# A change to a kernel

A Trainium2 kernel in raw Bass. Each change is traced through the code before it is run; then its result is given, and at the end why.

## The inputs

From the reference program:

~~~python
kernel_name = 'mk_gnn_resnorm_d1_gnn_r8_fbd0d4'
_drawn_inputs = setup_inputs
def setup_inputs(seed: int=0):
    np.random.seed(seed)
    _w = jnp.asarray
    def _rec_inputs():
        import jax
        import jax.numpy as jnp
        _gk = jax.random.key(seed)
        x = -0.0002117 + 1 * jax.random.normal(jax.random.fold_in(_gk, 1), (1250, 1024), jnp.float32)
        src = jax.random.randint(jax.random.fold_in(_gk, 2), (40000,), 0, 1250, jnp.int32)
        dst = jnp.minimum((1250 * jax.random.uniform(jax.random.fold_in(_gk, 3), (40000,)) ** 2.0).astype(jnp.int32), 9999)
        _o = jnp.argsort(dst, stable=True)
        src = src[_o]
        dst = dst[_o]
        return (x, src, dst)
    x, src, dst = _rec_inputs()
    def _L0_gnn_setup():
        import jax, jax.numpy as jnp
        import numpy as np
        N_NODES = 3125
        N_EDGES = 50000
        D = 1024
        def _sage_layer(h, edge_src, edge_dst, deg_inv, W_self, W_neigh, b):
            msg = h[edge_src]
            agg = jax.ops.segment_sum(msg, edge_dst, num_segments=h.shape[0])
            mean = agg * deg_inv[:, None]
            return h @ W_self + mean @ W_neigh + b
        key = jax.random.key(seed)
        ks = jax.random.split(key, 8)
        s = 1.0 / np.sqrt(D)
        return {'x': jax.random.normal(ks[0], (N_NODES, D), dtype=jnp.float32), 'edge_src': jax.random.randint(ks[1], (N_EDGES,), 0, N_NODES, dtype=jnp.int32), 'edge_dst': jax.random.randint(ks[2], (N_EDGES,), 0, N_NODES, dtype=jnp.int32), 'W_self0': jax.random.normal(ks[3], (D, D), dtype=jnp.float32) * s, 'W_neigh0': jax.random.normal(ks[4], (D, D), dtype=jnp.float32) * s, 'b0': jnp.zeros((D,), dtype=jnp.float32), 'W_self1': jax.random.normal(ks[5], (D, D), dtype=jnp.float32) * s, 'W_neigh1': jax.random.normal(ks[6], (D, D), dtype=jnp.float32) * s, 'b1': jnp.zeros((D,), dtype=jnp.float32)}
    _L0_gnn_all = _L0_gnn_setup()
    _L0_gnn_in = {k: v for k, v in _L0_gnn_all.items() if k in ('W_self0', 'W_neigh0', 'b0', 'W_self1', 'W_neigh1', 'b1')}
    del _L0_gnn_all
    return {'x': x, 'src': src, 'dst': dst, 'L0_gnn_W_self0': _L0_gnn_in['W_self0'], 'L0_gnn_W_neigh0': _L0_gnn_in['W_neigh0'], 'L0_gnn_b0': _L0_gnn_in['b0'], 'L0_gnn_W_self1': _L0_gnn_in['W_self1'], 'L0_gnn_W_neigh1': _L0_gnn_in['W_neigh1'], 'L0_gnn_b1': _L0_gnn_in['b1']}
def setup_inputs(seed=0):
    import zlib
    import numpy as np
    out = dict(_drawn_inputs(seed))
    spreads = {'L0_gnn_b0': (0.0, 0.1), 'L0_gnn_b1': (0.0, 0.1)}
    factors = {}
    for name, (base, spread) in spreads.items():
        noise = np.random.default_rng([zlib.crc32(name.encode()), seed]).standard_normal(out[name].shape)
        drawn = base * np.exp(spread * noise) if base else spread * noise
        out[name] = jnp.asarray(drawn.astype(out[name].dtype))
    for name, factor in factors.items():
        out[name] = (out[name] * factor).astype(out[name].dtype)
    return out
~~~

## The kernel

This version passes the check below. Parts that the changes do not touch are left out, as marked.

~~~python
from contextlib import ExitStack
import concourse.bass as bass
from concourse import mybir
ALU = mybir.AluOpType
ACT = mybir.ActivationFunctionType
AX = mybir.AxisListType
F32 = mybir.dt.float32
F16 = mybir.dt.float16
I32 = mybir.dt.int32
U16 = mybir.dt.uint16
RMAX = bass.bass_isa.ReduceOp.max
P = 128
WIN = 24
CK = 2
GR = 2
RING = 4
HOT = 8
LOT = 8
def gnn_kernel(nc, x, src, dst, Wn0, Ws0, b0, Wn1, Ws1, b1, out):
    N, D = x.shape
    E = src.shape[0]
    TP = 128
    EP = 125
    JT = -(-N // TP)
    NP = JT * TP
    LAST = N - (JT - 1) * TP
    KT = D // P
    HD = D // 2
    GE = CK * EP
    NG = E // GE
    NWIN = -(-N // WIN)
    NPAD = NP
    HN = JT * WIN
    assert TP == P and NWIN * WIN <= NPAD and D == P * KT and E == GE * NG and HD <= 512 and HN <= 512
    CH = [420, 420, N - 840]
    CO = [0, 420, 840]
    CD = [420, 420, NP - 840]
    DEG = (6, 7, 2)
    SELF = (4, 5, 3)
    BLK = JT * P
    RE = GR * GE
    NR = NG // GR
    GT = 8
    EARLY = HOT
    IT = JT // 2
    KEPT = KT - 1
    WIDE = (JT - 2, JT - 1)
    FIRST = EARLY + GT * (JT + len(WIDE))
    SAME = 7
    assert GT == KT == HOT == LOT and FIRST + GT * KEPT == NG and NR * RE == E
    def groups_of(t):
        if not isinstance(t, int) or t < WIDE[0]:
            return EARLY + GT * t, GT
        return EARLY + GT * t + GT * (t - WIDE[0]), 2 * GT
    assert SAME * GE + 2 * (GE - 1) <= 2048 + GE
    with ExitStack() as ctx:
        def sb(name, shape, dt):
            return ctx.enter_context(nc.sbuf_tensor(name, shape, dt))
        def sem(name):
            return ctx.enter_context(nc.semaphore(name))
        xz = sb("xz", [P, 2 * JT * D], F16)
        zh = sb("zh", [P, KT + 1, 2, BLK], F16)
        wn = sb("wn", [P, KT + 1, 2, D], F16)
        ws = sb("ws", [P, KT + 1, 2, D], F16)
        A = sb("A", [P, JT, NPAD], U16)
        scratch = sb("scratch", [P, 5120], F16)
        lohot = sb("lohot", [P, HOT, CK, P], F16)
        table = sb("table", [P, 5, GR * CK, NR], F32)
        basebc = sb("basebc", [P, NG], F32)
        base_i = sb("base_i", [1, NG], I32)
        iota_lo = sb("iota_lo", [P, P], F16)
        iota_q = sb("iota_q", [P, HN], F16)
        ident = sb("ident", [P, P], F32)
# ... lines 74 to 76 left out
        b0c = sb("b0c", [P, KT], F32)
        b0h = sb("b0h", [P, KT], F32)
        mx = sb("mx", [P, 5 * KT + 16], F32)
        hmx = sb("hmx", [P, 3 * KT], F32)
        S = sb("S", [P, 64], F32)
        nwin_i = sb("nwin_i", [1, 2], I32)
        SG = sb("SG", [P, 2, GR], F32)
# ... lines 84 to 87 left out
        ps = ctx.enter_context(nc.psum_tensor("ps", [P, 8, 512], F32))
# ... lines 89 to 94 left out
        AF = A[:].bitcast(F16)
        A32 = A[:].bitcast(I32)
        QH = HOT * CK * HN
# ... lines 98 to 114 left out
        obuf = [wnf[0:TP, 5 + i, :] for i in range(2)]
        def raw(w, k, n=1):
            return w[:, k + 1:k + 1 + n].rearrange("p k h d -> p k (h d)").bitcast(F32)
        rounded = scratch[0:TP, 0:NPAD]
        left = scratch[0:TP, NPAD:2 * NPAD]
        rest = nc.dram_tensor("rest", [TP, JT, NPAD], F16).ap()
        slices = lohot[0:TP].rearrange("p s c n -> p (s c n)")[:, 0:2 * CD[2]].rearrange("p (i n) -> p i n", i=2)
        def bank(b, n=2):
            return ps[:, b:b + n, :].rearrange("p b c -> p (b c)")
        col = {}
        def c(name, rows=P):
            i = col.setdefault(name, len(col))
            assert i < 64, name
            return S[0:rows, i:i + 1]
# ... lines 129 to 132 left out
        wn0_in = [sem(f"wn0_in{k}") for k in range(KT // 2)]
        w_in = {n: sem(f"{n}_in") for n in ("ws0", "wn1", "ws1")}
        b0_in = sem("b0_in")
# ... lines 136 to 143 left out
        edges_diag = sem("edges_diag")
        edges_spread = sem("edges_spread")
        table_ready = sem("table_ready")
        onehots_made = sem("onehots_made")
        counts_ready = sem("counts_ready")
        counts_copied = sem("counts_copied")
        counts_added = sem("counts_added")
        self_summed = sem("self_summed")
        self_kept = sem("self_kept")
        cs_ready = sem("cs_ready")
        passed = sem("passed")
        sums_done = sem("sums_done")
        win_step = sem("win_step")
        max_done = sem("max_done")
        maxes_ready = sem("maxes_ready")
        max_spread = sem("max_spread")
        scale_ready = sem("scale_ready")
        panel_ready = sem("panel_ready")
        high_ready = sem("high_ready")
# ... lines 163 to 187 left out
        o_ready = [sem(f"o_ready{h}") for h in range(2)]
        o_stored = [sem(f"o_stored{i}") for i in range(2)]
        rest_made = sem("rest_made")
        rest_step = sem("rest_step")
        rest_stored = sem("rest_stored")
        rest_in = [sem(f"rest_in{i}") for i in range(2)]
        rest_used = sem("rest_used")
        block = ctx.enter_context(nc.Block())
        WN = {"wn0": (wn, ws, Wn0), "ws0": (ws, ws, Ws0), "wn1": (ws, ws, Wn1), "ws1": (wn, wn, Ws1)}
        ORDER = ["x", "b0", "wn0", "ws0", "wn1", "h", "ws1"]
        SPLIT = ["wn0", "ws0", "wn1", "ws1"]
        MC = {"x": 0} | {n: JT + KT * m for m, n in enumerate(SPLIT)}
        def load_weights(eng, name):
            _, buf, dram = WN[name]
            d = dram.rearrange("(k p) d -> p k d", p=P)
            for k in range(0, KT, 2):
                landed = wn0_in[k // 2] if name == "wn0" else w_in[name]
                eng.dma_start(raw(buf, k, 2), d[:, k:k + 2, :]).then_inc(landed, 16)
        def low_part(eng, name, k):
            n = SPLIT.index(name)
            eng.wait_ge(w_high, n * KT + k + 1)
            w, wr, _ = WN[name]
            eng.scalar_tensor_tensor(w[:, bass.ds(k, 1), 1, :].rearrange("p k d -> p (k d)"),
                                     wr[:, bass.ds(k + 1, 1)].rearrange("p k h d -> p (k h d)").bitcast(F32),
                                     c("s_" + name),
                                     w[:, bass.ds(k, 1), 0, :].rearrange("p k d -> p (k d)"),
                                     ALU.mult, ALU.subtract).then_inc(w_low, 1)
        UNITS, TILES = 3, 3 + 3 * KT
        def load_slices(eng, turn, start, width):
            for j in range(JT):
                if not (isinstance(turn, int) and turn == 0 and j < 2):
                    eng.wait_ge(rest_used, JT * turn + j - 1)
                eng.dma_start(slices[:, j % 2, 0:width], rest[:, j, bass.ds(start, width)]).then_inc(rest_in[j % 2], 16)
        def slice_in(eng, turn, j):
            eng.wait_ge(rest_in[j % 2], 16 * (turn * (JT // 2) + j // 2 + 1))
            return slices[:, j % 2]
        def apart(eng):
            eng.sem_inc(passed, 1)
        @block.sync
        def _(sp):
            sp.dma_start(eraw[:, 0, :], dst.rearrange("(g e) -> g e", e=RE)).then_inc(edges_in, 16)
            sp.dma_start(eraw[:, 1, :], src.rearrange("(g e) -> g e", e=RE)).then_inc(edges_in, 16)
            for j in range(JT):
                rows = min(TP, N - j * TP)
# ... lines 232 to 234 left out
            load_weights(sp, "wn0")
            sp.dma_start(b0c[:], b0.rearrange("(f p) -> p f", p=P), allow_slow_non_contiguous=True).then_inc(b0_in, 16)
            sp.wait_ge(w_low, KT)
            load_weights(sp, "ws0")
# ... lines 239 to 254 left out
            sp.wait_ge(panel_ready, 3 * JT)
            sp.dma_start(b1bc, b1.rearrange("(a d) -> a d", a=1).to_broadcast([TP, D])).then_inc(b1_in, 16)
            def load_row(i, r, first=False):
                if not first:
                    sp.wait_ge(y_part, 2 * i + r - 1)
                rows = LAST if isinstance(i, int) and 2 * i + r == JT - 1 else TP
                sp.dma_start(xres[r][0:rows], x[bass.ds((2 * i + r) * TP, rows), :]).then_inc(x_again[r], 16)
            def store_row(i, r):
                for h in (1, 0):
                    half = slice(h * HD, (h + 1) * HD)
                    sp.wait_ge(o_ready[h], 2 * i + r + 1)
                    apart(sp)
                    rows = LAST if isinstance(i, int) and 2 * i + r == JT - 1 else TP
                    sp.dma_start(out[bass.ds((2 * i + r) * TP, rows), half], obuf[r][0:rows, half]).then_inc(o_stored[r], 16)
            def tile_slices(t):
                with sp.If(nwin > 1):
                    load_slices(sp, TILES + t, t * TP, TP)
# ... lines 272 to 286 left out
            for r in range(2):
                sp.wait_ge(o_stored[r], 32 * IT)
        @block.gpsimd
        def _(pool):
            own = [0]
            def link(ins):
                own[0] += 1
                ins.then_inc(pool_step, 1)
                pool.wait_ge(pool_step, own[0])
# ... lines 296 to 300 left out
            pool.iota(iota_lo[:], [[1, P]], base=0, channel_multiplier=0,
                      allow_small_or_imprecise_dtypes=True).then_inc(consts_ready, 1)
            pool.iota(iota_q[:], [[1, HN]], base=0, channel_multiplier=0,
                      allow_small_or_imprecise_dtypes=True).then_inc(consts_ready, 1)
            pool.memset(A32, 0).then_inc(A_zeroed, 1)
            pool.wait_ge(table_ready, 1)
            nwin = pool.value_load(nwin_i[0:1, 0:1], min_val=1, max_val=NWIN)
            def add(s, r, first, base):
                if not first:
                    pool.wait_ge(counts_added, s)
                pool.wait_ge(counts_copied, s + 1)
                apart(pool)
                a = A32[0:TP, :, bass.ds(base, WIN // 2)]
                pool.tensor_tensor(a, a, stage32[0:TP, r], ALU.add).then_inc(counts_added, 1)
            def adds(i):
                _, bases = nc.values_load_multi_w_load_instructions(
                    base_i[0:1, bass.ds(LOT * i, LOT)], engines=[pool.engine], min_val=0,
                    max_val=(NPAD - WIN) // 2, skip_runtime_bounds_check_because="clamped where it is computed")
                for r in range(LOT):
                    add(LOT * i + r, r % RING, isinstance(i, int) and i == 0 and r == 0, bases[r])
            def low_ws0(k, step):
                v = ws[:, bass.ds(k + 1, 1)].rearrange("p k h d -> p (k h d)").bitcast(F32)
                if step == 0:
                    pool.wait_ge(w_high, KT + k + 1)
                    pool.tensor_tensor(v, v, c("s_ws0").to_broadcast([P, 1, D]), ALU.mult).then_inc(ws0_scaled, 1)
                else:
                    pool.wait_ge(ws0_scaled, k + 1)
                    pool.tensor_tensor(ws[:, bass.ds(k, 1), 1, :].rearrange("p k d -> p (k d)"), v,
                                       ws[:, bass.ds(k, 1), 0, :].rearrange("p k d -> p (k d)"),
                                       ALU.subtract).then_inc(w_low, 1)
            def spread(n):
                pool.wait_ge(maxes_ready, n + 1)
                pool.partition_all_reduce(c("all" + ORDER[n]), c("max" + ORDER[n]), P, RMAX).then_inc(max_spread, 1)
            spread(0)
            pool.wait_ge(A_zeroed, 1)
            adds(0)
            spread(1)
            spread(2)
            with pool.Fori(1, 4) as i:
                adds(i)
            spread(3)
            adds(4)
            pool.wait_ge(scale_ready, 3)
            with pool.Fori(4, JT - 3) as t:
                adds(t + 1)
                for m in range(2):
                    low_ws0(t - 4, m)
            with pool.Fori(JT - 2, NG // LOT) as i:
                adds(i)
            with pool.If(nwin > 1):
# ... lines 351 to 360 left out
            def residual(i):
                for r in range(2):
                    pool.wait_ge(x_again[r], 16 * (i + 1))
                    pool.tensor_tensor(xres[r], xres[r], b1bc, ALU.add).then_inc(xb_ready, 1)
            with pool.Fori(0, IT) as i:
                residual(i)
        @block.tensor
        def _(pe):
# ... lines 369 to 375 left out
            pe.wait_ge(edges_diag, 1)
            pe.matmul(ps[:, 5, 0:2 * NG], ones[0:NR, :], eb.rearrange("p a g h -> p (a g h)"), start=True,
                      stop=True).then_inc(edges_spread, 1)
            def count(s, r, slot, banks):
                pe.wait_ge(onehots_made, s + 1)
                if not (isinstance(s, int) and s < banks):
                    pe.wait_ge(counts_copied, s - banks + 1)
                for k in range(CK):
                    ins = pe.matmul(ps[0:TP, 8 - banks + r, 0:HN], lohot[0:EP, slot, k, :],
                                    qhot[0:EP, slot, k, :],
                                    start=(k == 0), stop=(k == CK - 1))
                ins.then_inc(counts_ready, 1)
            for j in range(JT):
                pe.wait_ge(x_in[j], 16)
                if j == 2:
                    pe.wait_ge(table_ready, 1)
                if j >= 3:
                    pe.wait_ge(panel_out, j - 2)
                for k in range(KT):
                    b, o = divmod(k * P, 512)
                    ins = pe.transpose(ps[:, 2 * (j % 3) + b, o:o + TP], xraw[0:TP, j, k * P:(k + 1) * P],
                                       ident[0:TP, 0:TP])
                ins.then_inc(panel_ready, 1)
                if j == 2:
                    for s in range(EARLY):
                        count(s, s % 2, s % HOT, 2)
            def panel(i, r, lhs, w, layer):
                t = 2 * i + r
                pe.wait_ge(panel_out, (1 + layer) * JT + t - 1)
                if layer == 1 and isinstance(t, int) and t == 1:
                    pe.wait_ge(pre_ready, 3 * KT)
                s0, n = groups_of(t)
                for k in range(KT):
                    if layer == 0:
                        for g in range(k * n // KT, (k + 1) * n // KT):
                            count(s0 + g, g % RING, g % HOT, RING)
                        if isinstance(i, int) and t == 0:
                            pe.wait_ge(w_low, k + 1)
                    elif isinstance(i, int) and t == 0:
                        pe.wait_ge(h_low, 3 * (k + 1))
                    for a, bs in ((0, (0, 1)), (1, (0,))):
                        for b in bs:
                            for half in range(2):
                                ins = pe.matmul(ps[0:TP, 2 * r + half, :], lhs(a, k, t),
                                                w[:, k, b, half * HD:(half + 1) * HD],
                                                start=(k == 0 and a == 0 and b == 0),
                                                stop=(k == KT - 1 and a == 1))
                ins.then_inc(panel_ready, 1)
            def node_tiles(lhs, w, layer):
                for r in range(2):
                    panel(0, r, lhs, w, layer)
                with pe.Fori(1, IT - 1 + layer) as i:
                    for r in range(2):
                        panel(i, r, lhs, w, layer)
                if layer == 0:
                    for r in range(2):
                        panel(IT - 1, r, lhs, w, layer)
            pe.wait_ge(table_ready, 1)
            nwin = pe.value_load(nwin_i[0:1, 0:1], min_val=1, max_val=NWIN)
            pe.wait_ge(panel_out, JT)
            node_tiles(lambda a, k, t: xT[a][:, k, bass.ds(t * TP, TP)], wn, 0)
            def self_part(f, n, b, counts=None):
                for k in range(KT):
                    if counts is not None and (KT * n + k) % 3 == 0:
                        g = (KT * n + k) // 3
                        count(counts + g, g % RING, g % HOT, RING)
                    if isinstance(f, int) and f == 1 and n == 0:
                        pe.wait_ge(w_low, KT + k + 1)
                    for a, h in ((0, 0), (0, 1), (1, 0)):
                        ins = pe.matmul(ps[:, b, 0:CH[n]], ws[:, k, a, bass.ds(f * P, P)],
                                        xT[h][:, k, CO[n]:CO[n] + CH[n]],
                                        start=(k == 0 and a == 0 and h == 0), stop=(k == KT - 1 and a == 1))
                ins.then_inc(self_summed, 1)
# ... lines 449 to 456 left out
            with pe.If(nwin > 1):
                with pe.Fori(1, nwin) as w:
                    with pe.Fori(0, NG // HOT) as i:
                        for r in range(HOT):
                            count(w * NG + HOT * i + r, r % RING, r, RING)
            pe.wait_ge(counts_copied, nwin * NG)
            for n in range(3):
                self_part(0, n, SELF[n])
# ... lines 465 to 479 left out
            def neighbours(with_rest):
                for n in range(3):
                    if DEG[n] < 3:
                        pe.wait_ge(self_kept, 3 * KEPT)
                    for j in range(JT):
                        if with_rest:
# ... lines 486 to 545 left out
            def tiles(with_rest):
                tile(0, 0, True, with_rest)
                tile(0, 1, True, with_rest)
                with pe.Fori(1, IT) as i:
                    for r in range(2):
                        tile(i, r, False, with_rest)
# ... lines 552 to 556 left out
        def _(act):
            def take(s, r, banks):
                act.wait_ge(counts_ready, s + 1)
                if not (isinstance(s, int) and s < RING):
                    act.wait_ge(counts_added, s - RING + 1)
                act.activation(stage[0:TP, r], ps[0:TP, 8 - banks + r % banks, 0:HN].rearrange("p (j w) -> p j w", j=JT),
                               ACT.Copy).then_inc(counts_copied, 1)
            act.wait_ge(consts_ready, 2)
            for j in range(JT):
                act.wait_ge(x_in[j], 16)
                act.activation(unread[0:TP], xraw[0:TP, j, :], ACT.Abs,
                               accum_out=mx[0:TP, j:j + 1]).then_inc(sums_done, 1)
                act.wait_ge(sums_done, j + 1)
            for s in range(4):
                take(s, s % RING, 2)
            act.wait_ge(scale_ready, 1)
            for j in range(JT):
                act.wait_ge(panel_ready, j + 1)
                act.activation(xT[0][:, :, j * TP:(j + 1) * TP],
                               bank(2 * (j % 3)).rearrange("p (k n) -> p k n", n=P)[:, :, 0:TP],
                               ACT.Copy, scale=c("s_x")).then_inc(high_ready, 1)
                for s in {0: (4, 5), 1: (6,), 2: (7,)}.get(j, ()):
                    take(s, s % RING, 2)
                for k in {1: (0,), 2: (1,), 3: (2,), 4: (3,), 5: (4,), 6: (5, 6), 7: (7,)}.get(j, ()):
                    act.wait_ge(wn0_in[k // 2], 16)
                    act.activation(wn[:, KT, 0, :], raw(ws, k).rearrange("p k d -> p (k d)"), ACT.Abs,
                                   accum_out=mx[:, MC["wn0"] + k:MC["wn0"] + k + 1]).then_inc(sums_done, 1)
                    act.wait_ge(sums_done, JT + k + 1)
            def split(name, k):
                n = SPLIT.index(name)
                if name != "wn0":
                    act.wait_ge(w_low, n * KT + k)
                w, wr, _ = WN[name]
                act.activation(w[:, bass.ds(k, 1), 0, :].rearrange("p k d -> p (k d)"),
                               wr[:, bass.ds(k + 1, 1)].rearrange("p k h d -> p (k h d)").bitcast(F32),
                               ACT.Copy, scale=c("s_" + name)).then_inc(w_high, 1)
            def z0out(a, t):
                return zh[0:TP, 1:KT + 1, a, bass.ds(t * P, P)]
            def row_sums(k):
                act.wait_ge(w_in["ws0"], 16 * KT // 2)
                act.activation(wn[:, KT, 0, :], raw(ws, k).rearrange("p k d -> p (k d)"), ACT.Abs,
                               accum_out=mx[:, MC["ws0"] + k:MC["ws0"] + k + 1]).then_inc(sums_done, 1)
                act.wait_ge(sums_done, JT + KT + k + 1)
            def panels(i, layer, splits=None, sums=False):
                for r in range(2):
                    t = 2 * i + r
                    s0, n = groups_of(t)
                    for g in range(n if layer == 0 else GT):
                        if layer == 0 and isinstance(t, int) and t == 0:
                            for k in range(0 if g == 0 else g + 1, min(g + 2, KT)):
                                split("wn0", k)
                        if layer == 0:
                            take(s0 + g, g % RING, RING)
                        if splits == "ws0":
                            if isinstance(t, int) and t == JT - 1:
                                if g in (3, 4, 5):
                                    split(splits, KT - 6 + g)
                            elif g == 6:
                                split(splits, t - 4)
                        elif splits and g in (1, 5):
                            split(splits, 4 * i - 8 + 2 * r + g // 4)
                        if sums and g < (3 if r else 5):
                            row_sums(5 * r + g)
                    act.wait_ge(panel_ready, (1 + layer) * JT + t + 1)
                    p = bank(2 * r)[0:TP]
                    if layer == 0:
                        act.activation(z0out(0, t), p.rearrange("p (f c) -> p f c", f=KT), ACT.Copy,
                                       scale=2.0 ** -13).then_inc(high_ready, 1)
                    else:
                        act.activation(z1[0][:, bass.ds(t, 1), :].rearrange("p j d -> p (j d)"), p, ACT.Copy,
                                       scale=c("s_z1", TP)).then_inc(high_ready, 1)
            act.wait_ge(scale_ready, 2)
            panels(0, 0)
            panels(1, 0, sums=True)
            act.wait_ge(scale_ready, 3)
            with act.Fori(2, 4) as i:
                panels(i, 0, "ws0")
            panels(4, 0, "ws0")
            act.wait_ge(cs_ready, 1)
            with act.Fori(0, KEPT) as m:
                for n, some in enumerate(((0, 1, 2), (3, 4, 5), (6, 7))):
                    for g in some:
                        take(FIRST + m * GT + g, g % RING, RING)
                    act.wait_ge(self_summed, 3 * m + n + 1)
                    act.activation(selfb[:, bass.ds(m * N + CO[n], CH[n])], ps[:, n, 0:CH[n]], ACT.Copy,
                                   scale=c("cs")).then_inc(self_kept, 1)
            act.wait_ge(table_ready, 1)
            nwin = act.value_load(nwin_i[0:1, 0:1], min_val=1, max_val=NWIN)
# ... lines 645 to 649 left out
            def unit(f, n):
                v = 3 * f + n
                act.wait_ge(pre_ready, v + 1)
                apart(act)
                act.activation(h32[:, n, 0:CH[n]], pre[:, n, 0:CH[n]], ACT.Relu,
                               bias=b0h[:, bass.ds(f, 1)]).then_inc(h32_ready, 1)
                act.wait_ge(h32_ready, v + 1)
                act.activation(zflat[:, bass.ds(2 * f * BLK + CO[n], CH[n])], h32[:, n, 0:CH[n]],
                               ACT.Copy).then_inc(h_high, 1)
            with act.Fori(0, 3) as f:
                for n in range(3):
                    unit(f, n)
            act.wait_ge(scale_ready, 4)
            with act.Fori(3, KT - 1) as f:
                for n in range(3):
# ... lines 665 to 667 left out
            for n in range(3):
                unit(KT - 1, n)
            act.wait_ge(scale_ready, 5)
            with act.Fori(0, 2) as i:
                panels(i, 1)
            act.wait_ge(scale_ready, 6)
            with act.Fori(2, 4) as i:
                panels(i, 1, "ws1")
            panels(4, 1)
            def finish(i, r, first):
                t = 2 * i + r
                act.wait_ge(var_ready, t + 1)
                act.activation(ln[0:TP, r, 1:2], ln[0:TP, r, 0:1], ACT.Sqrt).then_inc(std_ready, 1)
                act.wait_ge(shift_ready, t + 1)
                if not first:
                    act.wait_ge(o_stored[r], 32 * i)
                act.activation(obuf[r][:, 0:HD], ybuf[r][:, 0:HD], ACT.Identity, bias=ln[0:TP, r, 3:4],
                               scale=ln[0:TP, r, 2:3]).then_inc(o_ready[0], 1)
            finish(0, 0, True)
            finish(0, 1, True)
# ... lines 688 to 691 left out
        def _(dve):
            own = [0]
            def link(ins):
                own[0] += 1
                ins.then_inc(dve_step, 1)
                dve.wait_ge(dve_step, own[0])
# ... lines 698 to 717 left out
            R = 1.5 * 2.0 ** 23
# ... lines 719 to 739 left out
            link(dve.tensor_scalar(base, base, fl[:, 6:7], None, ALU.mult))
            dve.tensor_scalar(base_i[:], basebc[0:1], 0.5, None, ALU.mult).then_inc(table_ready, 1)
            def find_q(step):
                bb = basebc[0:EP].rearrange("p (g h c) -> p h c g", h=GR, c=1).to_broadcast([EP, GR, CK, NR])
                qv = q[0:EP]
                step(dve.tensor_tensor(qv.rearrange("p (h c) g -> p h c g", h=GR),
                                       dv.rearrange("p (h c) g -> p h c g", h=GR), bb, ALU.subtract))
                step(dve.tensor_scalar(tmp, qv, 0.0, None, ALU.is_ge))
                step(dve.scalar_tensor_tensor(tmp, qv, float(WIN), tmp, ALU.is_lt, ALU.mult))
                step(dve.tensor_tensor(qv, qv, hiv, ALU.add))
                step(dve.tensor_tensor(qv, qv, tmp, ALU.mult))
                step(dve.tensor_scalar(qv, qv, -1.0, None, ALU.add))
            tmp = inside[0:EP]
            find_q(link)
            def onehots(s, r, row):
                if not (isinstance(s, int) and s < HOT):
                    dve.wait_ge(counts_ready, s - HOT + 1)
                for k in range(CK):
                    b = (r % GR) * CK + k
                    dve.tensor_scalar(lohot[0:EP, r, k, :], iota_lo[0:EP, :], lo[0:EP, b, bass.ds(row, 1)],
                                      None, ALU.is_equal)
                    ins = dve.tensor_scalar(qhot[0:EP, r, k, :], iota_q[0:EP, :], q[0:EP, b, bass.ds(row, 1)],
                                            None, ALU.is_equal)
                ins.then_inc(onehots_made, 1)
            def pow2(name, source):
                link(dve.tensor_scalar(c("t_" + name), source, 2.0 ** -40, None, ALU.max))
                link(dve.tensor_scalar(c("p_" + name).bitcast(I32), c("t_" + name).bitcast(I32), 0x7F800000, None,
                                       ALU.bitwise_and))
                link(dve.reciprocal(c("r_" + name), c("p_" + name)))
            def scale(name):
                n = ORDER.index(name)
                dve.wait_ge(max_spread, n + 1)
                pow2(name, c("all" + name))
                link(dve.tensor_scalar(c("s_" + name), c("r_" + name), 8192.0, None, ALU.mult))
            def signal(s):
                dve.sem_inc(s, 1)
            def tensor_max(name, n, cols):
                dve.tensor_reduce(c("max" + name), mx[:, cols:cols + n], AX.X, ALU.max).then_inc(maxes_ready, 1)
            def wmax(name, k):
                dve.wait_ge(w_in[name], 16 * KT // 2)
                dve.tensor_reduce(mx[:, bass.ds(MC[name] + k // 2, 1)],
                                  WN[name][1][:, bass.ds(k + 1, 2)].rearrange("p k h d -> p (k h d)").bitcast(F32),
                                  AX.X, ALU.max, apply_absolute_value=True).then_inc(max_done, 1)
            def xlow(j):
                dve.wait_ge(high_ready, j + 1)
                dve.scalar_tensor_tensor(xT[1][:, :, j * TP:(j + 1) * TP],
                                         bank(2 * (j % 3)).rearrange("p (k n) -> p k n", n=P)[:, :, 0:TP],
                                         c("s_x"), xT[0][:, :, j * TP:(j + 1) * TP],
                                         ALU.mult, ALU.subtract).then_inc(panel_out, 1)
            def ahead(s0, n):
                for s in range(s0, s0 + n):
                    onehots(s, s % HOT, s // GR)
            ahead(0, 5)
            dve.wait_ge(sums_done, JT)
            tensor_max("x", JT, 0)
            ahead(5, 1)
            scale("x")
            signal(scale_ready)
            ahead(6, 2)
            for j in range(JT):
                xlow(j)
                if j < HOT - 1:
                    ahead(EARLY + j, 1)
                if j == 7:
                    dve.wait_ge(b0_in, 16)
                    dve.tensor_reduce(c("maxb0"), b0c[:], AX.X, ALU.max,
                                      apply_absolute_value=True).then_inc(maxes_ready, 1)
                    dve.wait_ge(sums_done, JT + KT)
                    tensor_max("wn0", KT, MC["wn0"])
                    ahead(EARLY + j, 1)
                if j == 8:
                    scale("wn0")
                    signal(scale_ready)
            def low(t, r, layer):
                dve.wait_ge(high_ready, (1 + layer) * JT + t + 1)
                p = bank(2 * r)[0:TP]
                if layer == 0:
                    dve.scalar_tensor_tensor(zh[0:TP, 1:KT + 1, 1, bass.ds(t * P, P)],
                                             p.rearrange("p (f c) -> p f c", f=KT), 2.0 ** -13,
                                             zh[0:TP, 1:KT + 1, 0, bass.ds(t * P, P)],
                                             ALU.mult, ALU.subtract).then_inc(panel_out, 1)
                else:
                    dve.scalar_tensor_tensor(z1[1][:, bass.ds(t, 1), :].rearrange("p j d -> p (j d)"), p,
                                             c("s_z1", TP), z1[0][:, bass.ds(t, 1), :].rearrange("p j d -> p (j d)"),
                                             ALU.mult, ALU.subtract).then_inc(panel_out, 1)
            def nothing(i, m):
                pass
            def z_tile(i, r, extra=None):
                t = 2 * i + r
                s0, n = groups_of(t)
                for g in range(n):
                    if isinstance(t, int) and t == 0:
                        low_part(dve, "wn0", g)
                    else:
                        onehots(s0 + g, g % HOT, (s0 // GR if isinstance(s0, int) else EARLY // GR + t * (GT // GR)) + g // GR)
                        if g == 6:
                            low(t - 1, 1 - r, 0)
                    if extra:
                        extra(g)
            def max_ws0(g):
                if g == 3:
                    dve.wait_ge(sums_done, JT + KT + KT)
                    tensor_max("ws0", KT, MC["ws0"])
                if g == 7:
                    scale("ws0")
                    signal(scale_ready)
            def mul(o, a, b, f=1.0):
                link(dve.scalar_tensor_tensor(c(o), c(a), f, c(b), ALU.mult, ALU.mult))
            for t in range(4):
                z_tile(t // 2, t % 2, max_ws0 if t == 3 else None)
            with dve.Fori(2, JT // 2 - 1) as i:
                for r in range(2):
                    z_tile(i, r)
            link(dve.tensor_tensor(c("pw"), c("p_wn0"), c("p_ws0"), ALU.add))
            mul("bound", "p_x", "pw", 4.0)
            dve.wait_ge(max_spread, ORDER.index("b0") + 1)
            link(dve.tensor_tensor(c("bound"), c("bound"), c("allb0"), ALU.add))
            pow2("h", c("bound"))
# ... lines 858 to 865 left out
            z_tile(JT // 2 - 1, 0, lambda g: low_part(dve, "ws0", {3: 3, 11: 4}[g]) if g in (3, 11) else None)
            z_tile(JT // 2 - 1, 1, lambda g: low_part(dve, "ws0", g - 5) if g in (10, 11, 12) else None)
# ... lines 868 to 874 left out
            def groups(i, extra):
                for r in range(2):
                    if not (isinstance(i, int) and i == 0 and r == 0):
                        low(2 * i + r - 1, 1 - r, 1)
                    for m in range(2):
                        extra(i, 2 * r + m)
            nwin = dve.value_load(nwin_i[0:1, 0:1], min_val=1, max_val=NWIN)
            with dve.If(nwin > 1):
                with dve.Fori(1, nwin) as w:
                    dve.wait_ge(onehots_made, w * NG)
                    n_step = [0]
                    def step(ins):
                        n_step[0] += 1
                        ins.then_inc(win_step, 1)
                        dve.wait_ge(win_step, (w - 1) * 7 + n_step[0])
# ... lines 890 to 892 left out
                    with dve.Fori(0, NG // HOT) as i:
                        for r in range(HOT):
                            onehots(w * NG + HOT * i + r, r, i * (HOT // GR) + r // GR)
            dve.wait_ge(counts_added, nwin * NG)
            apart(dve)
            with dve.If(nwin > 1):
# ... lines 899 to 906 left out
            for n in range(3):
                dve.wait_ge(deg_ready, n + 1)
                dve.tensor_scalar(dinvbc[:, CO[n]:CO[n] + CD[n]], ps[:, DEG[n], 0:CD[n]], 1.0, c("r_ca"),
                                  ALU.max, ALU.mult).then_inc(deg_read, 1)
            dve.wait_ge(deg_read, 3)
            def hlow(f, n):
                dve.wait_ge(h_high, 3 * f + n + 1)
                dve.tensor_tensor(zflat[:, bass.ds((2 * f + 1) * BLK + CO[n], CH[n])], h32[:, n, 0:CH[n]],
                                  zflat[:, bass.ds(2 * f * BLK + CO[n], CH[n])], ALU.subtract).then_inc(h_low, 1)
                dve.tensor_reduce(hmx[:, bass.ds(3 * f + n, 1)], h32[:, n, 0:CH[n]], AX.X,
                                  ALU.max).then_inc(hmax_done, 1)
            def unit(f, n):
                v = 3 * f + n
                dve.wait_ge(unit_ready, v + 1)
                dve.tensor_tensor(pre[:, n, 0:CH[n]], ps[:, n, 0:CH[n]], dinvbc[:, CO[n]:CO[n] + CH[n]],
                                  ALU.mult).then_inc(dsum, 1)
                dve.wait_ge(dsum, v + 1)
                if isinstance(f, int) and f == 0:
                    dve.scalar_tensor_tensor(pre[:, n, 0:CH[n]], ps[:, SELF[n], 0:CH[n]], c("cs"), pre[:, n, 0:CH[n]],
                                             ALU.mult, ALU.add).then_inc(pre_ready, 1)
                else:
                    dve.tensor_tensor(pre[:, n, 0:CH[n]], pre[:, n, 0:CH[n]],
                                      selfb[:, bass.ds((f - 1) * N + CO[n], CH[n])], ALU.add).then_inc(pre_ready, 1)
            def units(f):
                for n in range(3):
                    if isinstance(f, int) and f == 0:
                        d = dinvbc[:, CO[n]:CO[n] + CD[n]]
                        link(dve.reciprocal(d, d))
                    unit(f, n)
                    if n:
                        hlow(f, n - 1)
                    elif not (isinstance(f, int) and f == 0):
                        hlow(f - 1, 2)
# ... lines 940 to 945 left out
            tensor_max("wn1", KT // 2, MC["wn1"])
# ... lines 947 to 954 left out
            dve.wait_ge(hmax_done, 3 * KT)
            dve.tensor_reduce(c("maxh"), hmx[:], AX.X, ALU.max).then_inc(maxes_ready, 1)
            dve.wait_ge(max_spread, ORDER.index("h") + 1)
            pow2("hs", c("allh"))
            link(dve.tensor_scalar(c("s_z1"), c("r_hs"), 2.0 ** -10, None, ALU.mult))
# ... lines 960 to 969 left out
            groups(1, lambda i, m: wmax("ws1", 2 * m))
            dve.wait_ge(max_done, 2 * (KT // 2))
            tensor_max("ws1", KT // 2, MC["ws1"])
# ... lines 973 to 976 left out
                groups(i, lambda i, m: low_part(dve, "ws1", 4 * i - 8 + m))
            groups(4, nothing)
            low(JT - 1, 1, 1)
            def finish(i, r, first):
# ... lines 981 to 985 left out
                if not first:
                    for h in range(2):
                        dve.wait_ge(o_ready[h], t - 1)
                dve.scalar_tensor_tensor(y, bank(g)[0:TP], c("cs1", TP), xres[r], ALU.mult, ALU.add).then_inc(y_part, 1)
                dve.wait_ge(y_part, t + 1)
                for h in range(2):
# ... lines 992 to 994 left out
                    dve.scalar_tensor_tensor(yh, ps[0:TP, g + 2 + h, :], dinvT[0:TP, bass.ds(t, 1)], yh,
                                             ALU.mult, ALU.add).then_inc(y_ready, 1)
                    dve.wait_ge(y_ready, 2 * t + h + 1)
                    apart(dve)
# ... lines 999 to 1003 left out
                dve.wait_ge(aggr_ready, t + 1)
                dve.tensor_scalar(ln[0:TP, r, 0:1], mv[0:TP, r, 1:2], 1e-5, None, ALU.add).then_inc(var_ready, 1)
                dve.wait_ge(std_ready, t + 1)
                dve.reciprocal(ln[0:TP, r, 2:3], ln[0:TP, r, 1:2]).then_inc(rstd_ready, 1)
                dve.wait_ge(rstd_ready, t + 1)
                dve.scalar_tensor_tensor(ln[0:TP, r, 3:4], mv[0:TP, r, 0:1], -1.0, ln[0:TP, r, 2:3],
# ... lines 1010 to 1014 left out
                dve.tensor_scalar(obuf[r][:, HD:D], y[:, HD:D], ln[0:TP, r, 2:3], ln[0:TP, r, 3:4],
                                  ALU.mult, ALU.add).then_inc(o_ready[1], 1)
            finish(0, 0, True)
            finish(0, 1, True)
# ... lines 1019 to 1021 left out
_INS = ["x", "src", "dst", "L0_gnn_W_neigh0", "L0_gnn_W_self0", "L0_gnn_b0", "L0_gnn_W_neigh1", "L0_gnn_W_self1",
        "L0_gnn_b1"]
def kernel(**inputs):
# ... lines 1025 to 1030 left out
    for name in _INS:
        a = _np.ascontiguousarray(inputs[name])
        arrays[f"in_{name}"] = a
        args.append(nc.dram_tensor(f"in_{name}", a.shape, _mybir.dt.from_np(a.dtype), kind="ExternalInput").ap())
    args.append(nc.dram_tensor("out_0", inputs["x"].shape, _mybir.dt.float32, kind="ExternalOutput").ap())
# ... lines 1036 to 1039 left out
~~~

## The check

Each version is built for the chip and then run in the instruction-level simulator with its race detector on. The run must end, and the outputs must be finite and agree with the reference within bounds. A version can fail by a data race, a semaphore race, a deadlock, NaN or inf, wrong values, a read of memory that it has not written, or a refusal by the build. The simulator fills memory that was never written with NaN and refuses most reads of bytes that still belong to an earlier tile.

## Change 1, to the kernel above

~~~diff
--- before.py
+++ after.py
@@ -6,6 +6,7 @@
 AX = mybir.AxisListType
 F32 = mybir.dt.float32
 F16 = mybir.dt.float16
+BF16 = mybir.dt.bfloat16
 I32 = mybir.dt.int32
 U16 = mybir.dt.uint16
 RMAX = bass.bass_isa.ReduceOp.max
@@ -41,18 +42,19 @@
     RE = GR * GE
     NR = NG // GR
     GT = 8
-    EARLY = HOT
+    EARLY = 4
     IT = JT // 2
     KEPT = KT - 1
-    WIDE = (JT - 2, JT - 1)
-    FIRST = EARLY + GT * (JT + len(WIDE))
+    FIRST = NG - GT * KEPT
     SAME = 7
-    assert GT == KT == HOT == LOT and FIRST + GT * KEPT == NG and NR * RE == E
+    assert GT == KT == HOT == LOT and NR * RE == E
     def groups_of(t):
-        if not isinstance(t, int) or t < WIDE[0]:
-            return EARLY + GT * t, GT
-        return EARLY + GT * t + GT * (t - WIDE[0]), 2 * GT
-    assert SAME * GE + 2 * (GE - 1) <= 2048 + GE
+        if not isinstance(t, int):
+            return HOT + GT * t, GT
+        return (EARLY, 0) if t == 0 else (12 * t - 8, 12) if t < 4 else (8 + 8 * t, 8) if t < 8 else (16 * t - 56, 16)
+    def at(s0, g, n):
+        return (s0 + g if isinstance(s0, int) else g) % n
+    assert groups_of(JT - 1)[0] + groups_of(JT - 1)[1] == FIRST
     with ExitStack() as ctx:
         def sb(name, shape, dt):
             return ctx.enter_context(nc.sbuf_tensor(name, shape, dt))
@@ -150,6 +152,7 @@
         counts_added = sem("counts_added")
         self_summed = sem("self_summed")
         self_kept = sem("self_kept")
+        gram_ready = sem("gram_ready")
         cs_ready = sem("cs_ready")
         passed = sem("passed")
         sums_done = sem("sums_done")
@@ -194,7 +197,7 @@
         rest_used = sem("rest_used")
         block = ctx.enter_context(nc.Block())
         WN = {"wn0": (wn, ws, Wn0), "ws0": (ws, ws, Ws0), "wn1": (ws, ws, Wn1), "ws1": (wn, wn, Ws1)}
-        ORDER = ["x", "b0", "wn0", "ws0", "wn1", "h", "ws1"]
+        ORDER = ["x", "wn0", "b0", "ws0", "wn1", "h", "ws1"]
         SPLIT = ["wn0", "ws0", "wn1", "ws1"]
         MC = {"x": 0} | {n: JT + KT * m for m, n in enumerate(SPLIT)}
         def load_weights(eng, name):
@@ -332,9 +335,9 @@
                 pool.wait_ge(maxes_ready, n + 1)
                 pool.partition_all_reduce(c("all" + ORDER[n]), c("max" + ORDER[n]), P, RMAX).then_inc(max_spread, 1)
             spread(0)
+            spread(1)
             pool.wait_ge(A_zeroed, 1)
             adds(0)
-            spread(1)
             spread(2)
             with pool.Fori(1, 4) as i:
                 adds(i)
@@ -385,6 +388,20 @@
                                     qhot[0:EP, slot, k, :],
                                     start=(k == 0), stop=(k == CK - 1))
                 ins.then_inc(counts_ready, 1)
+            def gram(k):
+                pe.wait_ge(wn0_in[k // 2], 16)
+                if k == 0:
+                    pe.wait_ge(counts_copied, EARLY)
+                for m in range(k, k + 2):
+                    top = raw(ws, m).rearrange("p k d -> p (k d)").bitcast(BF16).rearrange(
+                        "p (f c t) -> p f c t", f=KT, t=2)
+                    for f in range(KT):
+                        b, o = divmod(f * P, 512)
+                        ins = pe.matmul(ps[:, 6 + b, o:o + P], top[:, f, :, 1], top[:, f, :, 1],
+                                        start=(m == 0 and o == 0), stop=(m == KT - 1 and o == 512 - P),
+                                        skip_group_check=True)
+                if k == KT - 2:
+                    ins.then_inc(gram_ready, 1)
             for j in range(JT):
                 pe.wait_ge(x_in[j], 16)
                 if j == 2:
@@ -399,6 +416,8 @@
                 if j == 2:
                     for s in range(EARLY):
                         count(s, s % 2, s % HOT, 2)
+                if j in (4, 6, 8, 9):
+                    gram({4: 0, 6: 2, 8: 4, 9: 6}[j])
             def panel(i, r, lhs, w, layer):
                 t = 2 * i + r
                 pe.wait_ge(panel_out, (1 + layer) * JT + t - 1)
@@ -408,7 +427,7 @@
                 for k in range(KT):
                     if layer == 0:
                         for g in range(k * n // KT, (k + 1) * n // KT):
-                            count(s0 + g, g % RING, g % HOT, RING)
+                            count(s0 + g, at(s0, g, RING), at(s0, g, HOT), RING)
                         if isinstance(i, int) and t == 0:
                             pe.wait_ge(w_low, k + 1)
                     elif isinstance(i, int) and t == 0:
@@ -575,13 +594,6 @@
                 act.activation(xT[0][:, :, j * TP:(j + 1) * TP],
                                bank(2 * (j % 3)).rearrange("p (k n) -> p k n", n=P)[:, :, 0:TP],
                                ACT.Copy, scale=c("s_x")).then_inc(high_ready, 1)
-                for s in {0: (4, 5), 1: (6,), 2: (7,)}.get(j, ()):
-                    take(s, s % RING, 2)
-                for k in {1: (0,), 2: (1,), 3: (2,), 4: (3,), 5: (4,), 6: (5, 6), 7: (7,)}.get(j, ()):
-                    act.wait_ge(wn0_in[k // 2], 16)
-                    act.activation(wn[:, KT, 0, :], raw(ws, k).rearrange("p k d -> p (k d)"), ACT.Abs,
-                                   accum_out=mx[:, MC["wn0"] + k:MC["wn0"] + k + 1]).then_inc(sums_done, 1)
-                    act.wait_ge(sums_done, JT + k + 1)
             def split(name, k):
                 n = SPLIT.index(name)
                 if name != "wn0":
@@ -596,17 +608,14 @@
                 act.wait_ge(w_in["ws0"], 16 * KT // 2)
                 act.activation(wn[:, KT, 0, :], raw(ws, k).rearrange("p k d -> p (k d)"), ACT.Abs,
                                accum_out=mx[:, MC["ws0"] + k:MC["ws0"] + k + 1]).then_inc(sums_done, 1)
-                act.wait_ge(sums_done, JT + KT + k + 1)
+                act.wait_ge(sums_done, JT + k + 1)
             def panels(i, layer, splits=None, sums=False):
                 for r in range(2):
                     t = 2 * i + r
                     s0, n = groups_of(t)
                     for g in range(n if layer == 0 else GT):
-                        if layer == 0 and isinstance(t, int) and t == 0:
-                            for k in range(0 if g == 0 else g + 1, min(g + 2, KT)):
-                                split("wn0", k)
                         if layer == 0:
-                            take(s0 + g, g % RING, RING)
+                            take(s0 + g, at(s0, g, RING), RING)
                         if splits == "ws0":
                             if isinstance(t, int) and t == JT - 1:
                                 if g in (3, 4, 5):
@@ -626,6 +635,8 @@
                         act.activation(z1[0][:, bass.ds(t, 1), :].rearrange("p j d -> p (j d)"), p, ACT.Copy,
                                        scale=c("s_z1", TP)).then_inc(high_ready, 1)
             act.wait_ge(scale_ready, 2)
+            for k in range(KT):
+                split("wn0", k)
             panels(0, 0)
             panels(1, 0, sums=True)
             act.wait_ge(scale_ready, 3)
@@ -789,27 +800,34 @@
             def ahead(s0, n):
                 for s in range(s0, s0 + n):
                     onehots(s, s % HOT, s // GR)
-            ahead(0, 5)
+            ahead(0, EARLY)
             dve.wait_ge(sums_done, JT)
             tensor_max("x", JT, 0)
-            ahead(5, 1)
             scale("x")
             signal(scale_ready)
-            ahead(6, 2)
+            ahead(EARLY, HOT - EARLY)
             for j in range(JT):
                 xlow(j)
-                if j < HOT - 1:
-                    ahead(EARLY + j, 1)
-                if j == 7:
-                    dve.wait_ge(b0_in, 16)
-                    dve.tensor_reduce(c("maxb0"), b0c[:], AX.X, ALU.max,
-                                      apply_absolute_value=True).then_inc(maxes_ready, 1)
-                    dve.wait_ge(sums_done, JT + KT)
-                    tensor_max("wn0", KT, MC["wn0"])
-                    ahead(EARLY + j, 1)
-                if j == 8:
-                    scale("wn0")
-                    signal(scale_ready)
+            dve.wait_ge(gram_ready, 1)
+            squares = wn[:, KT].rearrange("p h d -> p (h d)").bitcast(F32).rearrange("p (f c) -> p f c", f=KT)
+            link(dve.tensor_tensor(squares, bank(6).rearrange("p (f c) -> p f c", f=KT),
+                                   ident[:].rearrange("p (a c) -> p a c", a=1).to_broadcast([P, KT, P]), ALU.mult))
+            dve.tensor_reduce(c("maxwn0"), squares, AX.XY, ALU.max).then_inc(maxes_ready, 1)
+            dve.wait_ge(max_spread, ORDER.index("wn0") + 1)
+            root = c("t_wn0").bitcast(I32)
+            link(dve.tensor_scalar(c("t_wn0"), c("allwn0"), 2.0 ** -80, None, ALU.max))
+            link(dve.tensor_scalar(root, root, 23, None, ALU.logical_shift_right))
+            link(dve.tensor_scalar(root, root, 127, None, ALU.add))
+            link(dve.tensor_scalar(c("p_wn0").bitcast(I32), root, 1, 23, ALU.logical_shift_right,
+                                   ALU.logical_shift_left))
+            link(dve.reciprocal(c("r_wn0"), c("p_wn0")))
+            link(dve.tensor_scalar(c("s_wn0"), c("r_wn0"), 8192.0, None, ALU.mult))
+            signal(scale_ready)
+            for k in range(KT):
+                low_part(dve, "wn0", k)
+            dve.wait_ge(b0_in, 16)
+            dve.tensor_reduce(c("maxb0"), b0c[:], AX.X, ALU.max,
+                              apply_absolute_value=True).then_inc(maxes_ready, 1)
             def low(t, r, layer):
                 dve.wait_ge(high_ready, (1 + layer) * JT + t + 1)
                 p = bank(2 * r)[0:TP]
@@ -828,17 +846,16 @@
                 t = 2 * i + r
                 s0, n = groups_of(t)
                 for g in range(n):
-                    if isinstance(t, int) and t == 0:
-                        low_part(dve, "wn0", g)
-                    else:
-                        onehots(s0 + g, g % HOT, (s0 // GR if isinstance(s0, int) else EARLY // GR + t * (GT // GR)) + g // GR)
-                        if g == 6:
-                            low(t - 1, 1 - r, 0)
+                    if not (isinstance(t, int) and s0 + g < HOT):
+                        onehots(s0 + g, at(s0, g, HOT), (s0 + g) // GR if isinstance(s0, int) else
+                                HOT // GR + t * (GT // GR) + g // GR)
+                    if g == 6:
+                        low(t - 1, 1 - r, 0)
                     if extra:
                         extra(g)
             def max_ws0(g):
                 if g == 3:
-                    dve.wait_ge(sums_done, JT + KT + KT)
+                    dve.wait_ge(sums_done, JT + KT)
                     tensor_max("ws0", KT, MC["ws0"])
                 if g == 7:
                     scale("ws0")
~~~

### Trace

1. Hunks, in order.
- BF16 name added.
- EARLY 8 to 4, WIDE removed, FIRST = NG - GT*KEPT, new `groups_of` table, new `at`.
- New semaphore `gram_ready`.
- ORDER swaps b0 and wn0.
- Pool: `spread(1)` moves ahead of `adds(0)`.
- PE: `gram(k)` into PSUM banks 6 and 7, called at j = 4, 6, 8, 9; `panel` takes its slots from `at`.
- ACT: wn0 row sums and takes 4..7 leave the x loop; wn0 splits run before `panels(0, 0)`; `row_sums` waits shift down by KT; takes use `at`.
- DVE: `ahead` shortened; squares of the gram diagonal, power-of-two root, wn0 low parts before the tiles; `z_tile` reindexed; `max_ws0` wait reduced.

2. Constants. N=1250, so JT=10 and IT=5; E=40000, GE=250, NG=160; KT=8, KEPT=7; FIRST = 160-56 = 104. For integer t the table gives t=0 (4,0), t=1 (4,12), t=2 (16,12), t=3 (28,12), t=4..7 (40,8) to (64,8), t=8 (72,16), t=9 (88,16). The end is 104, so the new assert holds. For a loop variable it gives 8+8t with 8 groups: t=4 gives 40 and t=7 gives 64, matching. For t=2 it gives 24 and for t=3 it gives 32, which do not match 16 and 28. The question is which engines walk t=2 and t=3 with a loop variable.

3. Before that, gram. Early counts use banks `8 - banks + r` = 6, 7. `pe.wait_ge(counts_copied, EARLY)` waits for 4, and ACT does four takes before its scale wait, so banks 6 and 7 are read out before gram writes. The transposes use banks 0 to 5. In each bank `start` is true only at m=0, o=0. The Trainium skill's PSUM page says this clears the bits of the whole bank, so the other three column blocks overwrite first and then add. Both operands are BF16 slices of `raw(ws, m)`, which `wn0_in[k // 2]` covers for m = k and k+1. `stop` is set on the last block. No fault here.

4. Squares. `dve.wait_ge(gram_ready, 1)` covers the reads of banks 6 and 7, as matmuls complete in order by the tensor engine page. The buffer `wn[:, KT]` is 2048 F16 = 1024 F32 = 8x128, which fits the shape. One tensor input is in PSUM and `ident` is in SBUF, which is legal. The later count writes to banks 6 and 7 come after PE passes `pe.wait_ge(w_low, k + 1)` in panel 0. Those increments come from `low_part`, which DVE issues after the linked squares. The ordering closes.

5. Scale. The exponent of the squared norm, plus 127 and halved, is the exponent of a root power. The integers stay below 400, exact in fp32 arithmetic, and each step is linked. Pool's `spread(1)` waits for two `maxes_ready`, x then wn0, matching ORDER; `spread(2)` waits for the third, b0, issued after the low parts. DVE needs no Pool `adds` before that, so there is no cycle.

6. Panel 0 and tile 1. PE panel 0 runs zero counts. ACT does its eight splits after `scale_ready` 2, and DVE's low parts follow `w_high`. Panel 1, static, runs counts 4..15 with slots `at(4,g,4)` = 0,1,2,3,... and HOT slots 4..7,0..7. ACT `panels(0, 0)` takes 4..15, and DVE's z_tile(0,1) makes 8..15, since `s0 + g < HOT` skips 4..7. Before onehots(15) DVE waits `counts_ready` 8, which PE can reach. At g=6 it runs low(0), giving `panel_out` 11. After panel 1, `counts_ready` is 16.

7. Tile 2, engine by engine. ACT calls `panels(1, 0, sums=True)` with integer i, hence t=2 starts at 16 with 12 groups. DVE has `for t in range(4): z_tile(t // 2, t % 2, ...)`, also integer, starting at 16. PE, however, has `with pe.Fori(1, IT - 1 + layer) as i`, which for layer 0 covers i=1,2,3, that is t=2..7, all with a loop variable. `node_tiles` is in no hunk. Inside it `groups_of(t)` takes the branch `return HOT + GT * t, GT`, so at t=2 PE starts at s=24 and skips 16..23.

8. Run that trip. PE passes `panel_out` 11 and, at k=0, g=0, calls count(24): `pe.wait_ge(onehots_made, s + 1)` waits for 25. It also has `pe.wait_ge(counts_copied, s - banks + 1)`, which waits for 21. DVE at t=2 makes 16..23: onehots(23) waits `counts_ready` 16, which is met. onehots(24) waits `counts_ready` 24-8+1 = 17. The 17th increment can only come from PE's count(24). So `onehots_made` stays at 24 and PE never gets its 25.

9. A second closed cycle on the same trip: ACT take(16) waits `counts_ready` 17, so `counts_copied` stays at 16 and never reaches 21. Could any other instruction raise `counts_ready`? Only `count` increments it, and PE is in order and stopped. Its total through panel 9 would be 4+12+48+32 = 96 against FIRST 104, confirming the eight missing groups.

10. Remaining places, briefly. `sums_done` with wn0's eight increments removed is 10 + 8, matching `dve.wait_ge(sums_done, JT + KT)`. `wn[:, KT]` is rewritten by `row_sums`, after ACT's `scale_ready` 2, which DVE signals after the squares and the reduce. No race is met before tile 2. Omitted parts of `tile`, `finish` and the like come later and do not decide.

11. Weighing. No printed line gives a build refusal or an earlier race. The mismatch between PE's loop over t=2, 3 and the static numbering of ACT and DVE stops PE, ACT and DVE on every schedule, with `counts_ready` at 16. The forecast is a hang.

Verdict before the run: it deadlocks (chance of passing: 3 in 100).

### Result

The version deadlocked.

~~~text
DeadlockException: Deadlock detected!
simulate(): machine quiescent with 17 timeline(s) still parked — deadlock:
  core 0 I-1699: parked on SemWait { wait: SyncWait { sync_type: semaphore, id: 132, ant_name: Some("onehots_made"), wait_mode: sem_ge_reg, wait_value: None, wait_reg: Some("PE_tmp_1695") }, receive_overhead_ns: 12 }
  core 0 I-5747: parked on SemWait { wait: SyncWait { sync_type: semaphore, id: 133, ant_name: Some("counts_ready"), wait_mode: sem_ge_imm, wait_value: Some(17), wait_reg: None }, receive_overhead_ns: 4 }
  core 0 I-6875: parked on SemWait { wait: SyncWait { sync_type: semaphore, id: 133, ant_name: Some("counts_ready"), wait_mode: sem_ge_imm, wait_value: Some(17), wait_reg: None }, receive_overhead_ns: 7 }
[cut]
~~~

## Trying a fix

Steps 7 and 8 found this fault. I-1699, on the register wait for `onehots_made`, fits PE's count(24); I-5747 and I-6875, on `counts_ready` 17, fit ACT's take(16) and DVE's onehots(24). PE must walk t=2 and t=3 statically, as its peers do.

~~~diff
--- before.py
+++ after.py
@@ -442,7 +442,7 @@
                 ins.then_inc(panel_ready, 1)
             def node_tiles(lhs, w, layer):
-                for r in range(2):
-                    panel(0, r, lhs, w, layer)
-                with pe.Fori(1, IT - 1 + layer) as i:
+                for t in range(4 - 2 * layer):
+                    panel(t // 2, t % 2, lhs, w, layer)
+                with pe.Fori(2 - layer, IT - 1 + layer) as i:
                     for r in range(2):
                         panel(i, r, lhs, w, layer)
~~~

Layer 0 now counts 4+12+12+12 groups before the loop, 32 in it and 32 after, reaching 104 with every number once. Layer 1 keeps its old bounds. The order through `spread(3)`, the ws0 splits and their low parts closes when recounted. What remains is risk in code never reached before: a left-out consumer of the new wn0 scale, or a late race. Both look unlikely. Chance of passing: 86 in 100.

The patched version passed the check.

The pass bears out the forecast's count of 104 and shows no later race or deadlock in the simulator; the patched version was not run on a chip. The patch cures the fault, adds no wait, and keeps the gram, the new scale and the group table. It gives up only the loop form for i = 1 in layer 0, which is now written out. Layer 1 keeps its bounds.

## Why change 1 failed

The rule comes from the code: group numbers are shared by PE, ACT and DVE through semaphore counts, so each must go through the same numbers in order with none left out, at places where the counts that its waits ask for can still be reached. Here PE skips 16..23, which ACT and DVE do not. Before the change, EARLY + GT*t with 8 groups below WIDE served integers and loop variables alike, which protected PE's loop. These are semaphore waits in the program itself, so a chip would hang too (not run); the Trainium skill's page on hangs lists unsatisfiable waits as a cause.

The trace in hindsight. The verdict before the run was right. Steps 7 and 8 decided it, and both hold. Step 9's total also recounts: 4+12+48+32 = 96 against 104. The patched version keeps the gram, squares and scale lines of steps 3 to 5, so their closings agree with its pass in the simulator; this says nothing about the chip. The left-out lines did not bear on the finding.

To carry over. When a helper that numbers work gives different results for a Python integer and a loop variable, evaluate it for every tile on each engine, loops in no hunk included, and compare the step numbers that their semaphore waits use.
